# A change to a kernel

A Trainium2 kernel in raw Bass. Each change is traced through the code before it is run; then its result is given, and at the end why.

## The inputs

From the reference program:

~~~python
kernel_name = 'mk_dlrm_tower_d1_rec_r8_2349a2'
~~~

The reference program's inputs, by name, type and shape:

~~~text
r_dense_features: float32 [512, 128]
ids: int32 [512, 26]
tbl_0: float32 [125000, 128]
tbl_1: float32 [12500, 128]
tbl_2: float32 [1250, 128]
tbl_3: float32 [1250, 128]
tbl_4: float32 [12500, 128]
tbl_5: float32 [1000, 128]
tbl_6: float32 [1000, 128]
tbl_7: float32 [1000, 128]
tbl_8: float32 [1250, 128]
tbl_9: float32 [12500, 128]
tbl_10: float32 [12500, 128]
tbl_11: float32 [1250, 128]
tbl_12: float32 [12500, 128]
tbl_13: float32 [12500, 128]
tbl_14: float32 [1250, 128]
tbl_15: float32 [12500, 128]
tbl_16: float32 [1000, 128]
tbl_17: float32 [1250, 128]
tbl_18: float32 [12500, 128]
tbl_19: float32 [1000, 128]
tbl_20: float32 [1250, 128]
tbl_21: float32 [1250, 128]
tbl_22: float32 [1250, 128]
tbl_23: float32 [1250, 128]
tbl_24: float32 [1000, 128]
tbl_25: float32 [1250, 128]
W_top1: float32 [607, 512]
b_top1: float32 [512]
W_top2: float32 [512, 256]
b_top2: float32 [256]
W_top3: float32 [256, 1]
~~~

## The kernel

This version passes the check below.

~~~python
from contextlib import ExitStack
import concourse.bass as bass
from concourse import mybir
F32 = mybir.dt.float32
F32R = mybir.dt.float32r
I32 = mybir.dt.int32
ALU = mybir.AluOpType
ACT = mybir.ActivationFunctionType
P = 128
BATCH, D, FIELDS = 512, 128, 26
H1, H2 = 512, 256
TILES = BATCH // P
SLOTS = FIELDS + 1
PITCH = 32
QUADS = P // PITCH
OC1, OC2 = H1 // P, H2 // P
TABLE_ROWS = [125000, 12500, 1250, 1250, 12500, 1000, 1000, 1000, 1250, 12500, 12500, 1250, 12500,
              12500, 1250, 12500, 1000, 1250, 12500, 1000, 1250, 1250, 1250, 1250, 1000, 1250]
HOT = [5, 6, 7, 16, 19, 24, 2]
NHOT = len(HOT)
KP = 125
KP_A = 112
KTS = [TABLE_ROWS[f] // KP for f in HOT]
KT_MAX = max(KTS)
STEP_COUNTS = sorted(set(KTS))
ROW_ID_AT = [sum(n for n in STEP_COUNTS if n < kt) for kt in KTS]
KS_ACT = [[4, 5, 6] if 0 < i < NHOT - 1 else [4, 5] for i in range(NHOT)]
RUNS_DVE = [[(0, 2), (2, 4)] + [(k, min(k + 2, KTS[i])) for k in range(max(KS_ACT[i]) + 1, KTS[i], 2)]
            for i in range(NHOT)]
STEP_AT = [sum(KTS[:i]) for i in range(NHOT)]
HOT_STEPS, PART_STEPS, TABLE_RING = 24, 20, 3
EARLY = 1 + NHOT
DIRECT = 2
SLOT_TABLES = HOT + [f for f in range(FIELDS) if f not in HOT]
COLD = SLOT_TABLES[NHOT:]
COLD_AT = [sum(TABLE_ROWS[f] for f in COLD[:k]) for k in range(len(COLD))]
MAIN = 16
EXTRA_WIDTHS = [w for w in (4, 2, 1) if (len(COLD) - MAIN) & w]
EXTRA_AT = [MAIN + sum(EXTRA_WIDTHS[:n]) for n in range(len(EXTRA_WIDTHS))]
GATHERS = [(EXTRA_AT[n], w, p) for n, w in enumerate(EXTRA_WIDTHS) for p in range(0, P, P // w)]
GATHERS += [(0, MAIN, p) for p in range(0, P, P // MAIN)]
NG, NX = len(GATHERS), len(COLD) - MAIN
assert NX <= 4 and NG == len(COLD)
BATCHES = [(0, NX), (NX, NX + 4), (NX + 4, NX + 8), (NX + 8, NX + 12), (NX + 12, NX + 14), (NX + 14, NX + 16)]
NB = len(BATCHES)
USES = NB // 2
ROW_SETS = 2
PARTS, BANKS, PER_BANK, BANK = 4, 2, 4, 512
PER_PART = BANKS * PER_BANK
COLS = QUADS * SLOTS
CHUNKS = PARTS + 1
STEPS = 3
STRIPS = SLOTS // STEPS
STRIP_ROWS = [2, 5, 8, 11, 14, 18, 20, 24, 26]
STRIP_AT = [sum(STRIP_ROWS[:q]) for q in range(STRIPS)]
assert sum(STRIP_ROWS) == P and all(n >= STEPS * q + STEPS - 1 for q, n in enumerate(STRIP_ROWS))
def build(nc, ins, out):
    with ExitStack() as ctx:
        def sb(name, shape, dt=F32):
            return ctx.enter_context(nc.sbuf_tensor(name, shape, dt))
        def ps(name, shape):
            return ctx.enter_context(nc.psum_tensor(name, shape, F32))
        def sem(name):
            return ctx.enter_context(nc.semaphore(name))
        cold_ids = sb("cold_ids_sb", [P, TILES + 1, NG], I32)
        cold_rows = sb("cold_rows", [P, TILES, NG], I32)
        dense = sb("dense", [P, TILES, D])
        ident = sb("ident", [P, P])
        rows = sb("rows", [P, ROW_SETS, NG, D])
        dense_t = sb("dense_t", [P, TILES, P])
        early = sb("early", [P, EARLY, (TILES - DIRECT) * P])
        vecs = sb("vecs", [P, 2, P, PITCH])
        dots = sb("dots", [P, TILES, PARTS, STEPS, PITCH])
        w1_dense = sb("w1_dense", [P, 2, H1])
        w1_fold = sb("w1_fold", [P, H1])
        w1_dots = sb("w1_dots", [P, STEPS, H1])
        w2 = sb("w2", [P, OC1, H2])
        w3 = sb("w3", [P, OC2])
        b1 = sb("b1", [P, OC1])
        b2 = sb("b2", [P, OC2])
        h1 = sb("h1", [P, OC1, P])
        h2 = sb("h2", [P, OC2, P])
        y = sb("y", [P, TILES])
        hot_ids = sb("hot_ids", [NHOT, BATCH], I32)
        hot_ids_r = sb("hot_ids_r", [NHOT, BATCH], F32R)
        ones_row = sb("ones_row", [NHOT, NHOT, P], F32R)
        table = sb("table", [P, TABLE_RING, KT_MAX, D])
        table_hi = sb("table_hi", [P, PART_STEPS, D], F32R)
        table_lo = sb("table_lo", [P, PART_STEPS, D], F32R)
        row_id = sb("row_id", [P, sum(STEP_COUNTS)])
        minus_row_id = sb("minus_row_id", [P, sum(STEP_COUNTS)])
        distance = sb("distance", [P, max(len(ks) for ks in KS_ACT), BATCH])
        one_hot = sb("one_hot", [P, HOT_STEPS, BATCH], F32R)
        sums_even = sb("sums_even", [SLOTS, STRIPS * PARTS * STEPS * PITCH])
        sums = [x.rearrange("a (q h j g s) -> a q h j g s", q=STRIPS, h=PARTS, j=STEPS, s=QUADS)
                for x in (sums_even[:, :],
                          table[0:SLOTS].rearrange("a r k d -> a (r k d)")[:, 0:STRIPS * PARTS * STEPS * PITCH])]
        ps_dve = ps("ps_dve", [P, 4, P])
        ps_act = ps("ps_act", [P, 4, P])
        ps_gram = ps("ps_gram", [P, 2 * BANKS, BANK])
        ps_h_bank = ps("ps_h_bank", [P, 2, BANK])
        ps_h_dve = ps_h_bank[:, 0, 0:H1 // 2].rearrange("h (o p) -> h o p", p=P)
        ps_h_act = ps_h_bank[:, 1, 0:H1 // 2].rearrange("h (o p) -> h o p", p=P)
        ps_h2_dve = ps_h_bank[:, 0, H1 // 2:H1 // 2 + P]
        ps_h2_act = ps_h_bank[:, 1, H1 // 2:H1 // 2 + P]
        ps_y = ps_h_bank[:, 0, H1 // 2 + P:H1 // 2 + P + 1]
        ps_pick = ps_gram[:, 2:4, :]
        ps_ids_dve = ps_gram[:, 0:2, :]
        ps_ids_act = ps_h_bank
        s_ids = sem("s_ids")
        s_cold_rows = sem("s_cold_rows")
        s_dense = sem("s_dense")
        s_hot_ids = sem("s_hot_ids")
        s_table = [sem(f"s_table{i}") for i in range(NHOT)]
        s_w1_dense = sem("s_w1_dense")
        s_w = sem("s_w")
        s_small = sem("s_small")
        s_zero = sem("s_zero")
        s_ident = sem("s_ident")
        s_row_id = sem("s_row_id")
        s_minus = sem("s_minus")
        s_pad = sem("s_pad")
        s_w1_fold = sem("s_w1_fold")
        s_ones_row = sem("s_ones_row")
        s_hot_ids_r = sem("s_hot_ids_r")
        s_ps_ids = sem("s_ps_ids")
        s_distance = sem("s_distance")
        s_hi = sem("s_hi")
        s_lo = sem("s_lo")
        s_hot_dve = sem("s_hot_dve")
        s_hot_act = sem("s_hot_act")
        s_picked = sem("s_picked")
        s_pick_read = sem("s_pick_read")
        s_rows = [[sem(f"s_rows{r}_{g}") for g in range(NB)] for r in range(ROW_SETS)]
        s_dense_tp = sem("s_dense_tp")
        s_dense_read = sem("s_dense_read")
        s_tp = sem("s_tp")
        s_dve_read = sem("s_dve_read")
        s_act_read = sem("s_act_read")
        s_early = sem("s_early")
        s_gram = sem("s_gram")
        s_sums_dve = sem("s_sums_dve")
        s_sums_act = sem("s_sums_act")
        s_dots = [sem(f"s_dots{t}") for t in range(TILES)]
        s_dots_pool = sem("s_dots_pool")
        s_h1_dve = sem("s_h1_dve")
        s_h1_act = sem("s_h1_act")
        s_h2_dve = sem("s_h2_dve")
        s_h2_act = sem("s_h2_act")
        s_y = sem("s_y")
        s_h_dve_read = sem("s_h_dve_read")
        s_h_act_read = sem("s_h_act_read")
        s_h2_dve_read = sem("s_h2_dve_read")
        s_h2_act_read = sem("s_h2_act_read")
        s_y_read = sem("s_y_read")
        s_out = sem("s_out")
        def steps_made(steps, i, n=0):
            return sum(len(x) for x in steps[:i]) + n
        def picked_before(step, ring):
            return 0 if step < ring else 1 + max(i for i in range(NHOT) if STEP_AT[i] <= step - ring)
        def chunks_to(t, part, half=1):
            return t * CHUNKS + part + (half if part == PARTS - 1 else 0) + 1
        def uses_to(t, g):
            return t * USES + g // 2 + 1
        def evictions(t, g):
            n0, n1 = BATCHES[g]
            bank = ps_dve if g % 2 == 0 else ps_act
            first = [n for n in range(n0, n1) if n == n0 or GATHERS[n][0] != GATHERS[n - 1][0]]
            for a, b in zip(first, first[1:] + [n1]):
                slot, w, p0 = GATHERS[a]
                yield (vecs[:, t % 2, p0:p0 + (b - a) * (P // w), EARLY + slot:EARLY + slot + w],
                       bank[:, a - n0:b - n0, :].rearrange("d n (p f) -> d (n p) f", f=w))
        def own_sums(t, part, s, half=None):
            g0, n = (0, PER_PART) if half is None else (half * PER_BANK, PER_BANK)
            b0 = part % 2 * BANKS + (half or 0)
            src = ps_gram[PITCH * s:PITCH * s + SLOTS, b0:b0 + n // PER_BANK, :].rearrange(
                "a k (g c) -> a (k g) c", g=PER_BANK)[:, :, SLOTS * s:SLOTS * (s + 1)]
            return (sums[t % 2][:, :, part, :, g0:g0 + n, s], src.rearrange("a g (q j) -> a q j g", q=STRIPS))
        def strip(t, q):
            n = STRIP_ROWS[q]
            return (dots[STRIP_AT[q]:STRIP_AT[q] + n, t].rearrange("p h j m -> p (h j m)"),
                    sums[t % 2][0:n, q].rearrange("a h j g s -> a (h j g s)"))
        block = ctx.enter_context(nc.Block())
        @block.sync
        def _(sp):
            def load_table(i):
                whole = ins[f"tbl_{HOT[i]}"].rearrange("(p k) d -> p k d", k=KTS[i])
                if i >= TABLE_RING:
                    sp.wait_ge(s_lo, i - TABLE_RING + 1)
                sp.dma_start(table[0:KP_A, i % TABLE_RING, 0:KTS[i]], whole[0:KP_A]).then_inc(s_table[i], 16)
                sp.dma_start(table[KP_A:KP, i % TABLE_RING, 0:KTS[i]], whole[KP_A:KP]).then_inc(s_table[i], 16)
            def move_strips(t, strips):
                sp.wait_ge(s_sums_dve, chunks_to(t, PARTS - 1))
                sp.wait_ge(s_sums_act, chunks_to(t, PARTS - 1))
                for q in strips:
                    dst, src = strip(t, q)
                    sp.dma_start(dst, src).then_inc(s_dots[t], 16)
            sp.dma_start(cold_ids[:, :, :], ins["cold_ids"]).then_inc(s_ids, 16)
            sp.dma_start(hot_ids[:, :], ins["hot_ids"]).then_inc(s_hot_ids, 16)
            load_table(0)
            sp.dma_start(dense[:, :, :], ins["r_dense_features"].rearrange("(p t) d -> p t d", t=TILES)
                         ).then_inc(s_dense, 16)
            load_table(1)
            for i in range(2, NHOT):
                sp.wait_ge(s_hi, i - 1)
                load_table(i)
            sp.wait_ge(s_hi, NHOT - 1)
            sp.dma_start(w1_dense[:, :, :], ins["w1_dense"]).then_inc(s_w1_dense, 16)
            sp.dma_start(b1[:, :], ins["b_top1"]).then_inc(s_small, 16)
            sp.dma_start(b2[:, :], ins["b_top2"]).then_inc(s_small, 16)
            sp.dma_start(w3[:, :], ins["W_top3"]).then_inc(s_small, 16)
            sp.dma_start(w1_dots[:, :, :], ins["w1_dots"]).then_inc(s_w, 16)
            sp.dma_start(w2[:, :, :], ins["W_top2"]).then_inc(s_w, 16)
            move_strips(0, range(STRIPS))
            move_strips(1, range(STRIPS))
            move_strips(2, range(STRIPS))
            move_strips(3, range(0, STRIPS, 3))
            sp.wait_ge(s_y_read, TILES)
            sp.dma_start(out.rearrange("(p t) o -> p (t o)", t=TILES), y[:, :]).then_inc(s_out, 16)
            sp.wait_ge(s_out, 16)
        @block.gpsimd
        def _(pool):
            nc.gpsimd.memset(ident[:, :], 0.0).then_inc(s_zero, 1)
            for n in STEP_COUNTS:
                at = ROW_ID_AT[KTS.index(n)]
                nc.gpsimd.iota(row_id[:, at:at + n], [[1, n]], base=0, channel_multiplier=n,
                               allow_small_or_imprecise_dtypes=True).then_inc(s_row_id, 1)
            pool.wait_ge(s_zero, 1)
            nc.gpsimd.affine_select(out=ident[:, :], in_=ident[:, :], compare_op=ALU.not_equal, fill=1.0,
                                    base=0, pattern=[[-1, P]], channel_multiplier=1).then_inc(s_ident, 1)
            pool.wait_ge(s_cold_rows, 1)
            for t in range(TILES):
                for g, (n0, n1) in enumerate(BATCHES):
                    if t >= ROW_SETS:
                        pool.wait_ge(s_tp, (t - ROW_SETS) * NB + g + 1)
                    for n in range(n0, n1):
                        pool.indirect_dma_start(
                            out=rows[:, t % ROW_SETS, n, :], out_offset=None, in_=ins["cold"],
                            in_offset=bass.IndirectOffsetOnAxis(ap=cold_rows[:, t, n:n + 1], axis=0),
                        ).then_inc(s_rows[t % ROW_SETS][g], 16)
            t = TILES - 1
            pool.wait_ge(s_sums_dve, chunks_to(t, PARTS - 1))
            pool.wait_ge(s_sums_act, chunks_to(t, PARTS - 1))
            for q in range(2, STRIPS, 3):
                dst, src = strip(t, q)
                pool.dma_start(dst, src).then_inc(s_dots_pool, 16)
        @block.tensor
        def _(pe):
            def spread_ids(i):
                if i >= 2:
                    pe.wait_ge(s_hot_dve, steps_made(RUNS_DVE, i - 1))
                    pe.wait_ge(s_distance, steps_made(KS_ACT, i - 1))
                for bank in (ps_ids_dve, ps_ids_act):
                    last = pe.matmul(bank[:, i % 2, :], ones_row[:, i, :], hot_ids_r[:, :], start=True, stop=True)
                last.then_inc(s_ps_ids, 1)
            def pick(i):
                pe.wait_ge(s_hi, i + 1)
                if i >= 2:
                    pe.wait_ge(s_pick_read, i - 1)
                def products(k, part):
                    return pe.matmul(ps_pick[:, i % 2, :], part[0:KP, (STEP_AT[i] + k) % PART_STEPS, :],
                                     one_hot[0:KP, (STEP_AT[i] + k) % HOT_STEPS, :],
                                     start=(part is table_hi and k == 0), stop=(part is table_lo and k == KTS[i] - 1))
                for k in range(KTS[i]):
                    if k == 4 and i + 2 < NHOT:
                        spread_ids(i + 2)
                    if k in KS_ACT[i]:
                        pe.wait_ge(s_hot_act, steps_made(KS_ACT, i, KS_ACT[i].index(k) + 1))
                    for n, (k0, _) in enumerate(RUNS_DVE[i]):
                        if k == k0:
                            pe.wait_ge(s_hot_dve, steps_made(RUNS_DVE, i, n + 1))
                    products(k, table_hi)
                    if k == 1:
                        pe.wait_ge(s_lo, i + 1)
                        products(0, table_lo)
                    if k >= 1:
                        last = products(k, table_lo)
                last.then_inc(s_picked, 1)
            def transposes(t, g):
                n0, n1 = BATCHES[g]
                pe.wait_ge(s_rows[t % ROW_SETS][g], (t // ROW_SETS + 1) * 16 * (n1 - n0))
                if g % 2 == 0:
                    bank = ps_dve
                    if (t, g) == (0, 0):
                        pe.wait_ge(s_dense_read, 1)
                    else:
                        pe.wait_ge(s_dve_read, uses_to(t, g) - 1)
                else:
                    bank = ps_act
                    if (t, g) != (0, 1):
                        pe.wait_ge(s_act_read, uses_to(t, g) - 1)
                for n in range(n0, n1):
                    last = pe.transpose(bank[:, n - n0, :], rows[:, t % ROW_SETS, n, :], ident[:, :])
                last.then_inc(s_tp, 1)
            def gram(t, part, half=None):
                if part == 0:
                    if t < DIRECT:
                        pe.wait_ge(s_pick_read, NHOT)
                    else:
                        pe.wait_ge(s_early, t - DIRECT + 1)
                    pe.wait_ge(s_dve_read, uses_to(t, 0))
                g = 1 + part + (half or 0)
                pe.wait_ge(s_dve_read if g % 2 == 0 else s_act_read, uses_to(t, g))
                n = t * PARTS + part - 2
                if n >= 0 and not half:
                    pe.wait_ge(s_sums_dve, chunks_to(n // PARTS, n % PARTS))
                    pe.wait_ge(s_sums_act, chunks_to(n // PARTS, n % PARTS))
                for g in range(PER_PART) if half is None else range(half * PER_BANK, (half + 1) * PER_BANK):
                    p0 = QUADS * (part * PER_PART + g)
                    c0 = g % PER_BANK * P
                    last = pe.matmul(ps_gram[:, part % 2 * BANKS + g // PER_BANK, c0:c0 + COLS],
                                     vecs[:, t % 2, p0:p0 + QUADS, :], vecs[:, t % 2, p0:p0 + QUADS, 0:SLOTS],
                                     start=True, stop=True)
                last.then_inc(s_gram, 1)
            def layer_1_dense(t):
                if t == 0:
                    pe.wait_ge(s_w1_fold, 1)
                else:
                    pe.wait_ge(s_h2_act_read, t)
                    pe.wait_ge(s_y_read, t)
                for bank, o0 in ((ps_h_act, OC1 // 2), (ps_h_dve, 0)):
                    for o in range(OC1 // 2):
                        pe.matmul(bank[:, o, :], w1_fold[:, (o0 + o) * P:(o0 + o + 1) * P], dense_t[:, t, :],
                                  start=(o == 0), stop=False, skip_group_check=True)
            def layer_1(t):
                if t == 0:
                    pe.wait_ge(s_w, 32)
                if t < TILES - 1:
                    pe.wait_ge(s_dots[t], 16 * STRIPS)
                else:
                    pe.wait_ge(s_dots[t], 16 * (STRIPS - STRIPS // 3))
                    pe.wait_ge(s_dots_pool, 16 * (STRIPS // 3))
                for bank, o0, s_done in ((ps_h_act, OC1 // 2, s_h1_act), (ps_h_dve, 0, s_h1_dve)):
                    for o in range(OC1 // 2):
                        for j in range(STEPS):
                            last = pe.matmul(bank[:, o, :], w1_dots[:, j, (o0 + o) * P:(o0 + o + 1) * P],
                                             dots[:, t, :, j, :],
                                             start=False, stop=(j == STEPS - 1), skip_group_check=True)
                    last.then_inc(s_done, 1)
            def layer_2(t):
                pe.wait_ge(s_h_act_read, t * 2 + 2)
                for c in (2, 3):
                    pe.matmul(ps_h2_act, w2[:, c, P:2 * P], h1[:, c, :], start=(c == 2), stop=False)
                pe.wait_ge(s_h_dve_read, t * 2 + 2)
                for c in (2, 3, 0, 1):
                    last = pe.matmul(ps_h2_dve, w2[:, c, 0:P], h1[:, c, :], start=(c == 2), stop=(c == 1))
                last.then_inc(s_h2_dve, 1)
                for c in (0, 1):
                    last = pe.matmul(ps_h2_act, w2[:, c, P:2 * P], h1[:, c, :], start=False, stop=(c == 1))
                last.then_inc(s_h2_act, 1)
            def layer_3(t):
                if t == 0:
                    pe.wait_ge(s_small, 48)
                pe.wait_ge(s_h2_dve_read, t + 1)
                pe.wait_ge(s_h2_act_read, t + 1)
                for c in range(OC2):
                    last = pe.matmul(ps_y, h2[:, c, :], w3[:, c:c + 1], start=(c == 0), stop=(c == OC2 - 1))
                last.then_inc(s_y, 1)
            pe.wait_ge(s_ones_row, 1)
            pe.wait_ge(s_hot_ids_r, 1)
            spread_ids(0)
            spread_ids(1)
            pe.wait_ge(s_ident, 1)
            pe.wait_ge(s_dense, 16)
            for t in range(TILES):
                last = pe.transpose(ps_dve[:, t, :], dense[:, t, :], ident[:, :])
            last.then_inc(s_dense_tp, 1)
            pick(0)
            pick(1)
            transposes(0, 0)
            pick(2)
            transposes(0, 1)
            pick(3)
            transposes(0, 2)
            pick(4)
            transposes(0, 3)
            pick(5)
            transposes(0, 4)
            transposes(0, 5)
            pick(6)
            transposes(1, 0)
            pe.wait_ge(s_pad, 2)
            pe.wait_ge(s_dense_read, 2)
            gram(0, 0)
            transposes(1, 1)
            gram(0, 1)
            transposes(1, 2)
            gram(0, 2)
            gram(0, 3, 0)
            gram(0, 3, 1)
            transposes(1, 3)
            gram(1, 0)
            transposes(1, 4)
            gram(1, 1)
            transposes(1, 5)
            gram(1, 2)
            gram(1, 3, 0)
            gram(1, 3, 1)
            layer_1_dense(0)
            transposes(2, 0)
            layer_1(0)
            transposes(2, 1)
            layer_2(0)
            gram(2, 0)
            layer_3(0)
            transposes(2, 2)
            layer_1_dense(1)
            gram(2, 1)
            transposes(2, 3)
            layer_1(1)
            gram(2, 2)
            layer_2(1)
            transposes(2, 4)
            gram(2, 3, 0)
            layer_3(1)
            transposes(2, 5)
            gram(2, 3, 1)
            layer_1_dense(2)
            transposes(3, 0)
            transposes(3, 1)
            gram(3, 0)
            layer_1(2)
            transposes(3, 2)
            layer_2(2)
            gram(3, 1)
            layer_3(2)
            layer_1_dense(3)
            transposes(3, 3)
            gram(3, 2)
            transposes(3, 4)
            gram(3, 3, 0)
            transposes(3, 5)
            gram(3, 3, 1)
            layer_1(3)
            layer_2(3)
            layer_3(3)
        @block.vector
        def _(dve):
            dve.wait_ge(s_ident, 1)
            nc.vector.tensor_copy(ones_row[:, :, :], ident[0:NHOT, 0:NHOT].unsqueeze(2).to_broadcast([NHOT, NHOT, P])
                                  ).then_inc(s_ones_row, 1)
            nc.vector.memset(vecs[:, 0, :, SLOTS:PITCH], 0.0).then_inc(s_pad, 1)
            dve.wait_ge(s_ids, 16)
            nc.vector.tensor_tensor(cold_rows[:, :, :], cold_ids[:, 0:TILES, :],
                                    cold_ids[:, TILES:TILES + 1, :].to_broadcast([P, TILES, NG]), ALU.add
                                    ).then_inc(s_cold_rows, 1)
            nc.vector.memset(vecs[:, 1, :, SLOTS:PITCH], 0.0).then_inc(s_pad, 1)
            dve.wait_ge(s_row_id, len(STEP_COUNTS))
            def read_transposed(t, g):
                dve.wait_ge(s_tp, t * NB + g + 1)
                for dst, src in evictions(t, g):
                    last = nc.vector.tensor_copy(dst, src)
                last.then_inc(s_dve_read, 1)
            def one_hots(i, n):
                k0, k1 = RUNS_DVE[i][n]
                at, shape = ROW_ID_AT[i], [KP, k1 - k0, BATCH]
                if n == 0:
                    dve.wait_ge(s_ps_ids, i + 1)
                before = picked_before(STEP_AT[i] + k1 - 1, HOT_STEPS)
                if before >= 1:
                    dve.wait_ge(s_picked, before)
                m = (STEP_AT[i] + k0) % HOT_STEPS
                nc.vector.tensor_tensor(
                    one_hot[0:KP, m:m + k1 - k0, :], ps_ids_dve[0:KP, i % 2, :].unsqueeze(1).to_broadcast(shape),
                    row_id[0:KP, at + k0:at + k1].unsqueeze(2).to_broadcast(shape), ALU.is_equal
                    ).then_inc(s_hot_dve, 1)
            def low_part(i):
                dve.wait_ge(s_hi, i + 1)
                for k0, k1, m in part_runs(i):
                    last = nc.vector.tensor_sub(table_lo[0:KP, m:m + k1 - k0], table[0:KP, i % TABLE_RING, k0:k1],
                                                table_hi[0:KP, m:m + k1 - k0].bitcast(F32))
                last.then_inc(s_lo, 1)
            for i in range(NHOT):
                one_hots(i, 0)
                low_part(i)
                if i == 2:
                    dve.wait_ge(s_dense_tp, 1)
                    nc.vector.tensor_copy(dense_t[:, :, :], ps_dve[:, :, :]).then_inc(s_dense_read, 1)
                if i == 3:
                    read_transposed(0, 0)
                if i == 5:
                    read_transposed(0, 2)
                for n in range(1, len(RUNS_DVE[i])):
                    one_hots(i, n)
                if i == 2:
                    dve.wait_ge(s_dense_read, 1)
                    nc.vector.tensor_copy(vecs[:, :, :, 0], dense_t[:, 0:DIRECT, :])
                    nc.vector.tensor_copy(early[:, 0, :].rearrange("d (t p) -> d t p", p=P), dense_t[:, DIRECT:TILES, :]
                                          ).then_inc(s_dense_read, 1)
            read_transposed(0, 4)
            read_transposed(1, 0)
            def read_sums(t, part, half=None):
                dve.wait_ge(s_gram, chunks_to(t, part, 1 if half is None else half))
                if part == 0 and t >= 2:
                    dve.wait_ge(s_dots[t - 2], 16 * STRIPS)
                for s in (0, 1):
                    last = nc.vector.tensor_copy(*own_sums(t, part, s, half))
                last.then_inc(s_sums_dve, 1)
            def relu_1(t):
                if t == 0:
                    dve.wait_ge(s_small, 48)
                dve.wait_ge(s_h1_dve, t + 1)
                for o in range(OC1 // 2):
                    nc.vector.tensor_scalar(h1[:, o, :], ps_h_dve[:, o, :], b1[:, o:o + 1], 0.0,
                                            ALU.add, ALU.max).then_inc(s_h_dve_read, 1)
            def relu_2(t):
                dve.wait_ge(s_h2_dve, t + 1)
                nc.vector.tensor_scalar(h2[:, 0, :], ps_h2_dve, b2[:, 0:1], 0.0,
                                        ALU.add, ALU.max).then_inc(s_h2_dve_read, 1)
            def read_y(t):
                dve.wait_ge(s_y, t + 1)
                nc.vector.tensor_copy(y[:, t:t + 1], ps_y).then_inc(s_y_read, 1)
            read_sums(0, 0)
            read_sums(0, 1)
            read_transposed(1, 2)
            read_sums(0, 2)
            read_sums(0, 3, 0)
            read_sums(0, 3, 1)
            dve.wait_ge(s_w1_dense, 16)
            nc.vector.tensor_add(w1_fold[:, :], w1_dense[:, 0, :], w1_dense[:, 1, :]).then_inc(s_w1_fold, 1)
            read_sums(1, 0)
            read_transposed(1, 4)
            read_sums(1, 1)
            read_sums(1, 2)
            read_sums(1, 3, 0)
            read_sums(1, 3, 1)
            read_transposed(2, 0)
            relu_1(0)
            relu_2(0)
            read_sums(2, 0)
            read_y(0)
            read_transposed(2, 2)
            read_sums(2, 1)
            relu_1(1)
            read_sums(2, 2)
            relu_2(1)
            read_transposed(2, 4)
            read_sums(2, 3, 0)
            read_y(1)
            read_sums(2, 3, 1)
            read_transposed(3, 0)
            read_sums(3, 0)
            relu_1(2)
            read_transposed(3, 2)
            relu_2(2)
            read_sums(3, 1)
            read_y(2)
            read_sums(3, 2)
            read_transposed(3, 4)
            read_sums(3, 3, 0)
            read_sums(3, 3, 1)
            relu_1(3)
            relu_2(3)
            read_y(3)
        @block.scalar
        def _(act):
            act.wait_ge(s_hot_ids, 16)
            nc.scalar.copy(hot_ids_r[:, :], hot_ids[:, :]).then_inc(s_hot_ids_r, 1)
            act.wait_ge(s_row_id, len(STEP_COUNTS))
            nc.scalar.mul(minus_row_id[:, :], row_id[:, :], -1.0).then_inc(s_minus, 1)
            def read_picked(i):
                act.wait_ge(s_picked, i + 1)
                nc.scalar.copy(vecs[:, :, :, 1 + i], ps_pick[:, i % 2, 0:DIRECT * P].rearrange(
                    "d (t p) -> d t p", p=P))
                nc.scalar.copy(early[:, 1 + i, :], ps_pick[:, i % 2, DIRECT * P:]).then_inc(s_pick_read, 1)
            def read_transposed(t, g):
                act.wait_ge(s_tp, t * NB + g + 1)
                for dst, src in evictions(t, g):
                    last = nc.scalar.copy(dst, src)
                last.then_inc(s_act_read, 1)
            def place_early(t):
                act.wait_ge(s_gram, chunks_to(t - 2, PARTS - 1))
                n = t - DIRECT
                nc.scalar.copy(vecs[:, t % 2, :, 0:EARLY].rearrange("d p f -> d f p"),
                               early[:, :, n * P:(n + 1) * P]).then_inc(s_early, 1)
            def round_table(i):
                act.wait_ge(s_table[i], 32)
                before = picked_before(STEP_AT[i] + KTS[i] - 1, PART_STEPS)
                if before >= 1:
                    act.wait_ge(s_picked, before)
                for k0, k1, m in part_runs(i):
                    last = nc.scalar.copy(table_hi[0:KP, m:m + k1 - k0], table[0:KP, i % TABLE_RING, k0:k1])
                last.then_inc(s_hi, 1)
            def distances(i):
                if i >= 1:
                    act.wait_ge(s_hot_act, steps_made(KS_ACT, i))
                act.wait_ge(s_ps_ids, i + 1)
                at = ROW_ID_AT[i]
                for n, k in enumerate(KS_ACT[i]):
                    nc.scalar.activation(distance[0:KP, n, :], ps_ids_act[0:KP, i % 2, :], ACT.Abs,
                                         bias=minus_row_id[0:KP, at + k:at + k + 1]).then_inc(s_distance, 1)
            def one_hots(i):
                before = picked_before(STEP_AT[i] + max(KS_ACT[i]), HOT_STEPS)
                if before >= 1:
                    act.wait_ge(s_picked, before)
                for n, k in enumerate(KS_ACT[i]):
                    act.wait_ge(s_distance, steps_made(KS_ACT, i, n + 1))
                    nc.scalar.activation(one_hot[0:KP, (STEP_AT[i] + k) % HOT_STEPS, :], distance[0:KP, n, :], ACT.Relu,
                                         bias=1.0, scale=-1.0).then_inc(s_hot_act, 1)
            round_table(0)
            act.wait_ge(s_minus, 1)
            for i in range(NHOT):
                distances(i)
                if i >= 2:
                    read_picked(i - 2)
                if i == 3:
                    read_transposed(0, 1)
                if i == 5:
                    read_transposed(0, 3)
                one_hots(i)
                if i + 1 < NHOT:
                    round_table(i + 1)
            read_picked(NHOT - 2)
            read_transposed(0, 5)
            read_picked(NHOT - 1)
            def read_sums(t, part, half=None):
                act.wait_ge(s_gram, chunks_to(t, part, 1 if half is None else half))
                if part == 0 and t >= 2:
                    act.wait_ge(s_dots[t - 2], 16 * STRIPS)
                for s in (2, 3):
                    last = nc.scalar.copy(*own_sums(t, part, s, half))
                last.then_inc(s_sums_act, 1)
            def relu_1(t):
                if t == 0:
                    act.wait_ge(s_small, 48)
                act.wait_ge(s_h1_act, t + 1)
                for o in range(OC1 // 2, OC1):
                    nc.scalar.activation(h1[:, o, :], ps_h_act[:, o - OC1 // 2, :], ACT.Relu,
                                         bias=b1[:, o:o + 1]).then_inc(s_h_act_read, 1)
            def relu_2(t):
                act.wait_ge(s_h2_act, t + 1)
                nc.scalar.activation(h2[:, 1, :], ps_h2_act, ACT.Relu, bias=b2[:, 1:2]).then_inc(s_h2_act_read, 1)
            def move_strips(t, strips):
                act.wait_ge(s_sums_dve, chunks_to(t, PARTS - 1))
                act.wait_ge(s_sums_act, chunks_to(t, PARTS - 1))
                for q in strips:
                    dst, src = strip(t, q)
                    act.dma_start(dst, src).then_inc(s_dots[t], 16)
            read_sums(0, 0)
            read_transposed(1, 1)
            read_sums(0, 1)
            read_sums(0, 2)
            read_sums(0, 3, 0)
            read_sums(0, 3, 1)
            read_transposed(1, 3)
            read_sums(1, 0)
            read_sums(1, 1)
            read_transposed(1, 5)
            place_early(2)
            read_sums(1, 2)
            read_sums(1, 3, 0)
            read_sums(1, 3, 1)
            relu_1(0)
            read_transposed(2, 1)
            relu_2(0)
            read_sums(2, 0)
            place_early(3)
            read_sums(2, 1)
            read_transposed(2, 3)
            relu_1(1)
            read_sums(2, 2)
            relu_2(1)
            read_sums(2, 3, 0)
            read_transposed(2, 5)
            read_sums(2, 3, 1)
            read_transposed(3, 1)
            read_sums(3, 0)
            relu_1(2)
            relu_2(2)
            read_sums(3, 1)
            read_transposed(3, 3)
            read_sums(3, 2)
            read_sums(3, 3, 0)
            read_transposed(3, 5)
            read_sums(3, 3, 1)
            move_strips(3, range(1, STRIPS, 3))
            relu_1(3)
            relu_2(3)
def part_runs(i):
    m = STEP_AT[i] % PART_STEPS
    n = min(KTS[i], PART_STEPS - m)
    return [(0, n, m)] + ([(n, KTS[i], 0)] if n < KTS[i] else [])
def lay_out(inputs):
    import numpy as np
    arrays = {n: np.ascontiguousarray(inputs[n]) for n in ["r_dense_features"] + [f"tbl_{f}" for f in HOT]}
    arrays["cold"] = np.concatenate([np.asarray(inputs[f"tbl_{f}"]) for f in COLD], axis=0)
    ids = np.asarray(inputs["ids"]).reshape(P, TILES, FIELDS)
    arrays["hot_ids"] = np.ascontiguousarray(ids[:, :, HOT].transpose(2, 1, 0).reshape(NHOT, BATCH))
    cold_ids = np.empty((P, TILES + 1, NG), ids.dtype)
    for n, (slot, w, p0) in enumerate(GATHERS):
        for k in range(w):
            cold_ids[k::w, 0:TILES, n] = ids[p0:p0 + P // w, :, COLD[slot + k]]
            cold_ids[k::w, TILES, n] = COLD_AT[slot + k]
    arrays["cold_ids"] = cold_ids
    w1 = np.asarray(inputs["W_top1"])
    pairs = w1[D:D + SLOTS * (SLOTS - 1) // 2]
    row_of = {pair: r for r, pair in enumerate((a, b) for a in range(SLOTS) for b in range(a + 1, SLOTS))}
    vector = [0] + [1 + f for f in SLOT_TABLES]
    arrays["w1_dense"] = np.ascontiguousarray(np.stack([w1[:D], w1[-D:]], axis=1))
    w1_dots = np.zeros((P, STEPS, H1), w1.dtype)
    for b in range(SLOTS):
        for a in range(b):
            w1_dots[STRIP_AT[b // STEPS] + a, b % STEPS] = pairs[row_of[min(vector[a], vector[b]),
                                                                       max(vector[a], vector[b])]]
    arrays["w1_dots"] = w1_dots
    arrays["b_top1"] = np.ascontiguousarray(np.asarray(inputs["b_top1"]).reshape(OC1, P).T)
    arrays["b_top2"] = np.ascontiguousarray(np.asarray(inputs["b_top2"]).reshape(OC2, P).T)
    arrays["W_top2"] = np.ascontiguousarray(np.asarray(inputs["W_top2"]).reshape(OC1, P, H2).transpose(1, 0, 2))
    arrays["W_top3"] = np.ascontiguousarray(np.asarray(inputs["W_top3"]).reshape(OC2, P).T)
    return arrays
def kernel(**inputs):
    import concourse.bacc as bacc
    from concourse.bass_utils import run_bass_kernel_spmd
    nc = bacc.Bacc("TRN2", target_bir_lowering=False, num_devices=1)
    arrays = lay_out(inputs)
    ins = {n: nc.dram_tensor(f"in_{n}", a.shape, mybir.dt.from_np(a.dtype), kind="ExternalInput").ap()
           for n, a in arrays.items()}
    out = nc.dram_tensor("out_y", (BATCH, 1), F32, kind="ExternalOutput").ap()
    build(nc, ins, out)
    r = run_bass_kernel_spmd(nc, [{f"in_{n}": a for n, a in arrays.items()}], core_ids=[0])
    return r.results[0]["out_y"]
~~~

## The check

Each version is built for the chip and then run in the instruction-level simulator with its race detector on. The run must end, and the outputs must be finite and agree with the reference within bounds. A version can fail by a data race, a semaphore race, a deadlock, NaN or inf, wrong values, a read of memory that it has not written, or a refusal by the build. The simulator fills memory that was never written with NaN and refuses most reads of bytes that still belong to an earlier tile.

## Change 1, to the kernel above

~~~diff
--- before.py
+++ after.py
@@ -91,6 +91,7 @@
         minus_row_id = sb("minus_row_id", [P, sum(STEP_COUNTS)])
         distance = sb("distance", [P, max(len(ks) for ks in KS_ACT), BATCH])
         one_hot = sb("one_hot", [P, HOT_STEPS, BATCH], F32R)
+        shift = sb("shift", [SLOTS, 2 * P])
         sums_even = sb("sums_even", [SLOTS, STRIPS * PARTS * STEPS * PITCH])
         sums = [x.rearrange("a (q h j g s) -> a q h j g s", q=STRIPS, h=PARTS, j=STEPS, s=QUADS)
                 for x in (sums_even[:, :],
@@ -104,6 +105,7 @@
         ps_h2_dve = ps_h_bank[:, 0, H1 // 2:H1 // 2 + P]
         ps_h2_act = ps_h_bank[:, 1, H1 // 2:H1 // 2 + P]
         ps_y = ps_h_bank[:, 0, H1 // 2 + P:H1 // 2 + P + 1]
+        ps_moved = ps_dve[:, 0, 0:STEPS * PITCH]
         ps_pick = ps_gram[:, 2:4, :]
         ps_ids_dve = ps_gram[:, 0:2, :]
         ps_ids_act = ps_h_bank
@@ -143,6 +145,9 @@
         s_sums_act = sem("s_sums_act")
         s_dots = [sem(f"s_dots{t}") for t in range(TILES)]
         s_dots_pool = sem("s_dots_pool")
+        s_shift = sem("s_shift")
+        s_moved = sem("s_moved")
+        s_moved_read = sem("s_moved_read")
         s_h1_dve = sem("s_h1_dve")
         s_h1_act = sem("s_h1_act")
         s_h2_dve = sem("s_h2_dve")
@@ -177,9 +182,9 @@
                 "a k (g c) -> a (k g) c", g=PER_BANK)[:, :, SLOTS * s:SLOTS * (s + 1)]
             return (sums[t % 2][:, :, part, :, g0:g0 + n, s], src.rearrange("a g (q j) -> a q j g", q=STRIPS))
         def strip(t, q):
-            n = STRIP_ROWS[q]
-            return (dots[STRIP_AT[q]:STRIP_AT[q] + n, t].rearrange("p h j m -> p (h j m)"),
-                    sums[t % 2][0:n, q].rearrange("a h j g s -> a (h j g s)"))
+            n, parts = STRIP_ROWS[q], PARTS if t < TILES - 1 else PARTS - 1
+            return (dots[STRIP_AT[q]:STRIP_AT[q] + n, t, 0:parts].rearrange("p h j m -> p (h j m)"),
+                    sums[t % 2][0:n, q, 0:parts].rearrange("a h j g s -> a (h j g s)"))
         block = ctx.enter_context(nc.Block())
         @block.sync
         def _(sp):
@@ -190,8 +195,9 @@
                 sp.dma_start(table[0:KP_A, i % TABLE_RING, 0:KTS[i]], whole[0:KP_A]).then_inc(s_table[i], 16)
                 sp.dma_start(table[KP_A:KP, i % TABLE_RING, 0:KTS[i]], whole[KP_A:KP]).then_inc(s_table[i], 16)
             def move_strips(t, strips):
-                sp.wait_ge(s_sums_dve, chunks_to(t, PARTS - 1))
-                sp.wait_ge(s_sums_act, chunks_to(t, PARTS - 1))
+                last_part = PARTS - 1 if t < TILES - 1 else PARTS - 2
+                sp.wait_ge(s_sums_dve, chunks_to(t, last_part))
+                sp.wait_ge(s_sums_act, chunks_to(t, last_part))
                 for q in strips:
                     dst, src = strip(t, q)
                     sp.dma_start(dst, src).then_inc(s_dots[t], 16)
@@ -214,7 +220,7 @@
             move_strips(0, range(STRIPS))
             move_strips(1, range(STRIPS))
             move_strips(2, range(STRIPS))
-            move_strips(3, range(0, STRIPS, 3))
+            move_strips(3, range(0, STRIPS, 2))
             sp.wait_ge(s_y_read, TILES)
             sp.dma_start(out.rearrange("(p t) o -> p (t o)", t=TILES), y[:, :]).then_inc(s_out, 16)
             sp.wait_ge(s_out, 16)
@@ -239,9 +245,9 @@
                             in_offset=bass.IndirectOffsetOnAxis(ap=cold_rows[:, t, n:n + 1], axis=0),
                         ).then_inc(s_rows[t % ROW_SETS][g], 16)
             t = TILES - 1
-            pool.wait_ge(s_sums_dve, chunks_to(t, PARTS - 1))
-            pool.wait_ge(s_sums_act, chunks_to(t, PARTS - 1))
-            for q in range(2, STRIPS, 3):
+            pool.wait_ge(s_sums_dve, chunks_to(t, PARTS - 2))
+            pool.wait_ge(s_sums_act, chunks_to(t, PARTS - 2))
+            for q in range(1, STRIPS, 2):
                 dst, src = strip(t, q)
                 pool.dma_start(dst, src).then_inc(s_dots_pool, 16)
         @block.tensor
@@ -328,8 +334,9 @@
                 if t < TILES - 1:
                     pe.wait_ge(s_dots[t], 16 * STRIPS)
                 else:
-                    pe.wait_ge(s_dots[t], 16 * (STRIPS - STRIPS // 3))
-                    pe.wait_ge(s_dots_pool, 16 * (STRIPS // 3))
+                    pe.wait_ge(s_dots[t], 16 * (STRIPS - STRIPS // 2))
+                    pe.wait_ge(s_dots_pool, 16 * (STRIPS // 2))
+                    pe.wait_ge(s_moved_read, 1)
                 for bank, o0, s_done in ((ps_h_act, OC1 // 2, s_h1_act), (ps_h_dve, 0, s_h1_dve)):
                     for o in range(OC1 // 2):
                         for j in range(STEPS):
@@ -337,13 +344,26 @@
                                              dots[:, t, :, j, :],
                                              start=False, stop=(j == STEPS - 1), skip_group_check=True)
                     last.then_inc(s_done, 1)
+            def move_last_part():
+                t, part = TILES - 1, PARTS - 1
+                pe.wait_ge(s_shift, 2)
+                pe.wait_ge(s_sums_dve, chunks_to(t, part))
+                pe.wait_ge(s_sums_act, chunks_to(t, part))
+                for q in range(STRIPS):
+                    n = STRIP_ROWS[q]
+                    last = pe.matmul(ps_moved, shift[0:n, P - STRIP_AT[q]:2 * P - STRIP_AT[q]],
+                                     sums[t % 2][0:n, q, part].rearrange("a j g s -> a (j g s)"),
+                                     start=(q == 0), stop=(q == STRIPS - 1))
+                last.then_inc(s_moved, 1)
             def layer_2(t):
                 pe.wait_ge(s_h_act_read, t * 2 + 2)
                 for c in (2, 3):
                     pe.matmul(ps_h2_act, w2[:, c, P:2 * P], h1[:, c, :], start=(c == 2), stop=False)
+                for c in (2, 3):
+                    pe.matmul(ps_h2_dve, w2[:, c, 0:P], h1[:, c, :], start=(c == 2), stop=False)
                 pe.wait_ge(s_h_dve_read, t * 2 + 2)
-                for c in (2, 3, 0, 1):
-                    last = pe.matmul(ps_h2_dve, w2[:, c, 0:P], h1[:, c, :], start=(c == 2), stop=(c == 1))
+                for c in (0, 1):
+                    last = pe.matmul(ps_h2_dve, w2[:, c, 0:P], h1[:, c, :], start=False, stop=(c == 1))
                 last.then_inc(s_h2_dve, 1)
                 for c in (0, 1):
                     last = pe.matmul(ps_h2_act, w2[:, c, P:2 * P], h1[:, c, :], start=False, stop=(c == 1))
@@ -407,30 +427,31 @@
             layer_1_dense(1)
             gram(2, 1)
             transposes(2, 3)
+            transposes(2, 4)
+            gram(2, 2)
+            transposes(2, 5)
+            gram(2, 3, 0)
+            gram(2, 3, 1)
             layer_1(1)
-            gram(2, 2)
+            transposes(3, 0)
             layer_2(1)
-            transposes(2, 4)
-            gram(2, 3, 0)
             layer_3(1)
-            transposes(2, 5)
-            gram(2, 3, 1)
+            transposes(3, 1)
             layer_1_dense(2)
-            transposes(3, 0)
-            transposes(3, 1)
             gram(3, 0)
             layer_1(2)
             transposes(3, 2)
             layer_2(2)
             gram(3, 1)
             layer_3(2)
+            transposes(3, 3)
             layer_1_dense(3)
-            transposes(3, 3)
             gram(3, 2)
             transposes(3, 4)
+            transposes(3, 5)
             gram(3, 3, 0)
-            transposes(3, 5)
             gram(3, 3, 1)
+            move_last_part()
             layer_1(3)
             layer_2(3)
             layer_3(3)
@@ -439,11 +460,11 @@
             dve.wait_ge(s_ident, 1)
             nc.vector.tensor_copy(ones_row[:, :, :], ident[0:NHOT, 0:NHOT].unsqueeze(2).to_broadcast([NHOT, NHOT, P])
                                   ).then_inc(s_ones_row, 1)
-            nc.vector.memset(vecs[:, 0, :, SLOTS:PITCH], 0.0).then_inc(s_pad, 1)
             dve.wait_ge(s_ids, 16)
             nc.vector.tensor_tensor(cold_rows[:, :, :], cold_ids[:, 0:TILES, :],
                                     cold_ids[:, TILES:TILES + 1, :].to_broadcast([P, TILES, NG]), ALU.add
                                     ).then_inc(s_cold_rows, 1)
+            nc.vector.memset(vecs[:, 0, :, SLOTS:PITCH], 0.0).then_inc(s_pad, 1)
             nc.vector.memset(vecs[:, 1, :, SLOTS:PITCH], 0.0).then_inc(s_pad, 1)
             dve.wait_ge(s_row_id, len(STEP_COUNTS))
             def read_transposed(t, g):
@@ -518,6 +539,9 @@
             read_sums(0, 3, 1)
             dve.wait_ge(s_w1_dense, 16)
             nc.vector.tensor_add(w1_fold[:, :], w1_dense[:, 0, :], w1_dense[:, 1, :]).then_inc(s_w1_fold, 1)
+            nc.vector.memset(shift[:, :], 0.0).then_inc(s_shift, 1)
+            dve.wait_ge(s_shift, 1)
+            nc.vector.tensor_copy(shift[:, P:P + SLOTS], ident[0:SLOTS, 0:SLOTS]).then_inc(s_shift, 1)
             read_sums(1, 0)
             read_transposed(1, 4)
             read_sums(1, 1)
@@ -531,14 +555,14 @@
             read_y(0)
             read_transposed(2, 2)
             read_sums(2, 1)
+            read_transposed(2, 4)
+            read_sums(2, 2)
+            read_sums(2, 3, 0)
+            read_sums(2, 3, 1)
             relu_1(1)
-            read_sums(2, 2)
+            read_transposed(3, 0)
             relu_2(1)
-            read_transposed(2, 4)
-            read_sums(2, 3, 0)
             read_y(1)
-            read_sums(2, 3, 1)
-            read_transposed(3, 0)
             read_sums(3, 0)
             relu_1(2)
             read_transposed(3, 2)
@@ -549,6 +573,9 @@
             read_transposed(3, 4)
             read_sums(3, 3, 0)
             read_sums(3, 3, 1)
+            dve.wait_ge(s_moved, 1)
+            nc.vector.tensor_copy(dots[:, TILES - 1, PARTS - 1].rearrange("p j m -> p (j m)"), ps_moved
+                                  ).then_inc(s_moved_read, 1)
             relu_1(3)
             relu_2(3)
             read_y(3)
@@ -630,12 +657,6 @@
             def relu_2(t):
                 act.wait_ge(s_h2_act, t + 1)
                 nc.scalar.activation(h2[:, 1, :], ps_h2_act, ACT.Relu, bias=b2[:, 1:2]).then_inc(s_h2_act_read, 1)
-            def move_strips(t, strips):
-                act.wait_ge(s_sums_dve, chunks_to(t, PARTS - 1))
-                act.wait_ge(s_sums_act, chunks_to(t, PARTS - 1))
-                for q in strips:
-                    dst, src = strip(t, q)
-                    act.dma_start(dst, src).then_inc(s_dots[t], 16)
             read_sums(0, 0)
             read_transposed(1, 1)
             read_sums(0, 1)
@@ -657,12 +678,12 @@
             place_early(3)
             read_sums(2, 1)
             read_transposed(2, 3)
+            read_sums(2, 2)
+            read_transposed(2, 5)
+            read_sums(2, 3, 0)
+            read_sums(2, 3, 1)
             relu_1(1)
-            read_sums(2, 2)
             relu_2(1)
-            read_sums(2, 3, 0)
-            read_transposed(2, 5)
-            read_sums(2, 3, 1)
             read_transposed(3, 1)
             read_sums(3, 0)
             relu_1(2)
@@ -670,10 +691,9 @@
             read_sums(3, 1)
             read_transposed(3, 3)
             read_sums(3, 2)
+            read_transposed(3, 5)
             read_sums(3, 3, 0)
-            read_transposed(3, 5)
             read_sums(3, 3, 1)
-            move_strips(3, range(1, STRIPS, 3))
             relu_1(3)
             relu_2(3)
 def part_runs(i):
~~~

### Trace

1. The hunks, in order.
- New SBUF `shift` [27, 256] fp32. New view `ps_moved = ps_dve[:, 0, 0:96]`. New semaphores `s_shift`, `s_moved`, `s_moved_read`.
- `strip` moves only parts 0..2 when t = 3. SP and Pool wait for part 2 instead of part 3, and the nine strips are divided even/odd between them.
- `layer_1(3)` has new counts and a wait on `s_moved_read`.
- New `move_last_part` on PE.
- `layer_2`: products c = 2, 3 into `ps_h2_dve` now stand before the wait on `s_h_dve_read`.
- PE order is changed for tiles 2 and 3. DVE's first pad memset moves, `shift` is built, DVE order changes for tiles 2 and 3, and `ps_moved` is copied to `dots`.
- ACT loses `move_strips` and gets a new order.

2. Space. `shift` adds 1024 bytes per partition. The large tensors: table 15360, hi and lo 20480, one_hot 49152, rows 19456, vecs 32768, dots 6144, early 8192, dense/ident/dense_t 4608, w1 12288, w2 4096, h1/h2 3072, ids 4096, ones_row 3584, distance 6144, sums_even 13824, and about 900 of small ones. The new total is near 205,200 against about 212,992 usable, so it fits. PSUM gains only a view.

3. Does `shift` place rows correctly? `memset(shift)`, a wait on `s_shift` 1, then a copy of the 27x27 identity to columns 128..154, bringing `s_shift` to 2. DVE waited on `s_ident` at its start. The stationary operand is `shift[0:n, P - STRIP_AT[q]:2 * P - STRIP_AT[q]]`. Row a has its one at column 128 + a, which is output row STRIP_AT[q] + a. q = 0: n = 2, columns 128..255, rows 0, 1. q = 4: STRIP_AT = 26, n = 11, columns 102..229, rows 26..36. q = 8: STRIP_AT = 102, n = 26, columns 26..153, rows 102..127. All 128 rows are covered once, start on q = 0 and stop on q = 8. The mapping is right.

4. Are the moved operands written? `pe.wait_ge(s_sums_dve, chunks_to(3, 3))` is 15 + 3 + 1 + 1 = 20, likewise for ACT. That is after both halves of part 3, with s = 0, 1 from DVE and 2, 3 from ACT, g = 0..7, 27 rows. Every byte of `sums[1][0:n, q, 3]` is defined. The 96 columns (j g s) match `dots[:, 3, 3]` as (j m).

5. Does `ps_moved` hit a live bank? Its bank last held transposes(3, 4). DVE runs `read_transposed(3, 4)` before `read_sums(3, 3, 0)`, and 20 on `s_sums_dve` comes later still; gram(3, 3, 0) also waited for `s_dve_read` 12. The copy waits on `s_moved`, and nothing writes this bank afterwards. Closed.

6. Strip counts. SP issues q = 0, 2, 4, 6, 8: 80 = 16 * (9 - 4). Pool issues q = 1, 3, 5, 7: 64. ACT's removed DMAs are covered by these two. Both wait for chunks_to(3, 2) = 18, when parts 0..2 are complete. The DMAs read `0:3` while part 3 is being written, at disjoint bytes; their writes to `dots[:, 3, 0:3]` are disjoint from DVE's `dots[:, 3, 3]`. `layer_1(3)` waits for all three producers.

7. Could the new orders deadlock? transposes(2, 4) needs `s_dve_read` 8, from read_transposed(2, 2), already ahead on DVE. gram(2, 2) needs `s_act_read` 8 and sums 11, both ahead. gram(2, 3, 0) needs `s_dve_read` 9: DVE does read_transposed(2, 4) before read_sums(2, 2). gram(2, 3, 1) needs `s_act_read` 9: ACT does read_transposed(2, 5) before read_sums(2, 3, 0). Then layer_1(1), transposes(3, 0) (needs 9), layer_2(1), layer_3(1) match DVE's relu_1, read_transposed(3, 0), relu_2, read_y. transposes(3, 5) needs `s_act_read` 11, from read_transposed(3, 3), which precedes read_sums(3, 2) on ACT. gram(3, 3, 0) needs sums chunks_to(3, 1) = 17, ahead on both. No cycle appears.

8. The pad memset. It is only delayed behind `s_ids`; PE still waits for `s_pad` 2 before gram(0, 0). Closed.

9. `layer_2`: who holds the bank of `ps_h2_dve`? `ps_h_dve = ps_h_bank[:, 0, 0:256]` and `ps_h2_dve = ps_h_bank[:, 0, 256:384]`. Each `ps_h_bank[:, k, :]` is 512 fp32, one 2 KiB bank, so both views lie in bank 0 of this tensor on all 128 partitions.

10. Is DVE finished with that bank when the moved products issue? The wait above them is `pe.wait_ge(s_h_act_read, t * 2 + 2)`, which counts ACT's two reads in bank 1. DVE's `relu_1` reads `ps_h_dve[:, o, :]` for o = 0, 1 and raises `s_h_dve_read`; PE waits for that only after the moved lines. For t = 0, PE needs ACT's count 2, while DVE's count may be 0 or 1. The old code had all four products after that wait.

11. Does another edge order them? PE raises `s_h1_act` first, then six more products later `s_h1_dve`; ACT's relu does not wait for DVE. For t = 1 PE runs transposes(3, 0) between, but that needs only `s_dve_read` 9, from before relu_1(1). For t = 2, transposes(3, 2) needs `s_dve_read` 10, from read_transposed(3, 0), again before relu_1(2). For t = 0, transposes(2, 1) waits on ACT. For t = 3 nothing lies between. No edge from DVE's relu_1(t) to the moved products exists for any t.

12. Do disjoint columns excuse it? The Trainium skill's PSUM page states that a TensorE write and a VectorE read on one bank and quadrant collide even at different columns, raise an error and corrupt the read. Here all four quadrants are shared. The values of `ps_h_dve` are not overwritten, and the start flag clears bits only after its groups ended, so wrong values by overwriting do not arise; the fault is the unordered bank access. Overlap is plausible: DVE's relu starts six products after ACT's, as ACT's two activations finish.

13. Weighing: the moving product, strip counts and reordered queues all close. The open place is `layer_2`, which first occurs at tile 0 and recurs at every tile. The forecast is a PSUM bank conflict between PE and DVE, with some doubt left in case ACT's activations always end later than DVE's.

Verdict before the run: it fails with a data race (chance of passing: 22 in 100).

### Result

The version failed with a data race.

~~~text
PsumBankConflict: PSUM bank conflict (core 0): DVE READ(ps_h_bank) and the earlier PE WRITE(ps_h_bank) both use PSUM bank 6, partitions 0-31, and nothing orders them: the earlier instruction is PE instruction #263 and engine DVE is only synchronized with PE instructions through #255.
Prior Instruction I-781 :  PE Matmult out=[dt.float32@ps_h_bank_set+256:[[1024, 128], [1, 128]]] in=[dt.float32@h1_set+384:[[512, 128], [1, 128]], dt.float32@w2_set+768:[[1024, 128], [1, 128]]] start_tensor_calc=False stop_tensor_calc=False tile_size=(128, 128) tile_position=(0, 0) 
Current Instruction I-1175 : DVE TensorScalarPtr wait:S[s_h1_dve]>=1 out=[dt.float32@h1_set:[[512, 128], [1, 128]]] in=[dt.float32@ps_h_bank_set:[[1024, 128], [1, 128]], dt.float32@b1_set:[[4, 128], [1, 1]], 0] op0=AluOpType.add reverse0=False op1=AluOpType.max reverse1=False apply_transpose=False is_tensor_scalar_addr=False is_scalar_tensor_tensor=False is_tensor_tensor_scan=False negate_second_output=False  update:S[s_h_dve_read]++1
~~~

## Trying a fix

Steps 9 to 11 found this fault. PE's `ps_h_bank_set+256` with `h1_set+384` and `w2_set+768` is the moved `ps_h2_dve` product at c = 3; DVE's `s_h1_dve` >= 1 identifies `relu_1(0)`. DVE knows PE only through #255, not #263. Both views share bank 6.

~~~diff
--- before.py
+++ after.py
@@ -360,7 +360,7 @@
                 for c in (2, 3):
                     pe.matmul(ps_h2_act, w2[:, c, P:2 * P], h1[:, c, :], start=(c == 2), stop=False)
+                pe.wait_ge(s_h_dve_read, t * 2 + 2)
                 for c in (2, 3):
                     pe.matmul(ps_h2_dve, w2[:, c, 0:P], h1[:, c, :], start=(c == 2), stop=False)
-                pe.wait_ge(s_h_dve_read, t * 2 + 2)
                 for c in (0, 1):
                     last = pe.matmul(ps_h2_dve, w2[:, c, 0:P], h1[:, c, :], start=False, stop=(c == 1))
~~~

The wait for both DVE reads now precedes every write to `ps_h2_dve`, at all four tiles. From PE, DVE's `relu_1` needs only `s_h1_dve`, already raised by `layer_1`, so no new cycle arises. Counts and space stay as they were, and the last-part move and queue orders remain. The leftover risk is a fault in those parts that this early stop hid; their waits close on a recount. Chance of passing: 90 in 100.

The patched version passed the check.

The pass confirms that waiting for `s_h_dve_read` before the moved products closes the fault; the patched version was not run on a chip. It cures the fault. Given up is the early start of those products: `layer_2` now issues its products and waits in the original order at all four tiles. The part-3 move and the new queue orders stay; they passed together, and none was tested alone.

## Why change 1 failed

The rule that decides the case is ownership by bank and quadrant, not by address; it comes from the Trainium skill's PSUM page. Before the change, all four products into `ps_h2_dve` stood behind the wait for both of DVE's reads.

A chip is harmed wherever the two accesses overlap: the page reports an error status and wrong reads. Whether they overlap in time here: not run.

The trace in hindsight. Steps 9 to 11 decided it, and they hold. The real cause was reached before the run.

Step 3 is false: "q = 4: STRIP_AT = 26, n = 11, columns 102..229, rows 26..36". `STRIP_ROWS[4]` is 14, so the rows are 26..39; 11 belongs to q = 3. The conclusion that 128 rows are covered survives, since the strips sum to 128.

Step 13's doubt "in case ACT's activations always end later than DVE's" is settled: the message reports missing order, "nothing orders them", which timing does not supply. The patched version passed, so no second fault showed behind the first.

To carry over. When a matmul moves ahead of a semaphore wait, find every other engine that may still be reading or writing the destination's PSUM bank in a quadrant that the matmul writes. Check that a remaining wait, direct or through another engine, orders those accesses before the matmul, even if the columns are disjoint.
